# Chained expert-routed, conditionally mixed and low-rank-adapted dense layers over token tiles

A Trainium2 kernel in raw Bass, and a series of changes to it. Each change is traced through the code, then its result is given.

A setup phase runs 61 groups of matmuls that multiply 128-column blocks of `stat` by 512-column chunks of `mov`, each operand split into a rounded `hi` part and a remainder `lo`; the scalar engine writes the `hi` part of each product and the vector engine the `lo` part. The products go to the HBM tables `t2`, `t3` and `tu2` and to the SBUF operands `w` and `b03`, while `tu3` receives the split rows of `u3`. `tiles` then pipelines the 128-token tiles: step `i` runs the front half of tile `i` (dense product, router gates, expert term in `ps_y`) and the back half of tile `i - 1` (mixing, two adapter terms and bias through `ps_o`). The sync engine loads per-tile data, the pool engine places the chosen adapter columns, the tensor engine multiplies, and the scalar and vector engines round, subtract and gate. Every engine has its own instruction stream, and counting semaphores order the engines' uses of SBUF, PSUM and HBM against one another.

## The inputs

The reference program's inputs, by name, type and shape:

~~~text
x: float32 [64, 64, 1024]
itok_B_0_7: int32 [64]
itok_B_0_15: int32 [64]
itok_B_4_50: int32 [64]
itok_B_0_23: int32 [64]
L0_cond_W: float32 [1024, 1024]
L0_cond_Wr: float32 [8, 1024]
L0_cond_A: float32 [8, 16, 1024]
L0_cond_B: float32 [8, 1024, 16]
L1_cond_weights: float32 [16, 64, 64]
L2_cond_A: float32 [64, 1024, 16]
L2_cond_B: float32 [64, 16, 1024]
L3_cond_W: float32 [1024, 1024]
L3_cond_b: float32 [1024]
L3_cond_lora_As: float32 [32, 1024, 16]
L3_cond_lora_Bs: float32 [32, 16, 1024]
~~~

## The kernel

This version passes the check below.

~~~python
import numpy as np
import concourse.bass as bass
from concourse import mybir
from contextlib import ExitStack
P = 128
TOKENS = 128
HALF = 512
def at(i, n):
    return i == n
def build(nc, x, stat, mov, a0, wr, wc, u3, u2k, d3k, bias3, lang_ids, ids, out):
    F32, F32R, I32, U32 = mybir.dt.float32, mybir.dt.float32r, mybir.dt.int32, mybir.dt.uint32
    ACT = mybir.ActivationFunctionType
    ALU = mybir.AluOpType
    TILES, _, KB, _ = x.shape
    D = KB * P
    EXPERTS = wr.shape[2]
    TB = wc.shape[1]
    BT = TOKENS // TB
    RANK = u2k.shape[3]
    BR = BT * RANK
    ER = EXPERTS * RANK
    HL = ER + EXPERTS
    MD = 2 * BR
    NE2, NE3 = u2k.shape[0], d3k.shape[0]
    LANG_BIAS, SCALE0, SCALE3 = 5.0, 2.0, 2.0
    COND, AD2, AD3 = range(3)
    hi, lo = 0, 1
    PASSES = ((hi, hi), (lo, hi), (hi, lo))
    M0_BLOCKS, B0_BLOCK, U2_BLOCKS = list(range(KB)), KB, list(range(KB + 1, 2 * KB + 1))
    D_CHUNKS, M3_CHUNKS = (0, 1, 2), (3, 4)
    GROUPS = [(c, s) for c in D_CHUNKS for s in M0_BLOCKS + [B0_BLOCK]]
    GROUPS += [(c, s) for c in M3_CHUNKS for s in U2_BLOCKS + [B0_BLOCK] + M0_BLOCKS]
    G = len(GROUPS)
    FIRST = [min(g for g in range(G) if GROUPS[g][0] == c) for c in range(5)]
    LAST = [max(g for g in range(G) if GROUPS[g][0] == c) for c in range(5)]
    PER = HALF // RANK
    ROW = (KB + 1) * RANK
    RING, BANKS = 4, 4
    STORES = 8
    def stat_adds(g):
        return sum(GROUPS[n][1] in M0_BLOCKS for n in range(g + 1))
    def piece(c, k):
        return c * KB + k
    def has_identity(c, k):
        return c in M3_CHUNKS and k // (KB // 2) == c - M3_CHUNKS[0]
    def mov_adds(c, k):
        return sum(has_identity(n // KB, n % KB) for n in range(piece(c, k) + 1))
    def pieces_at(g):
        return [(c + 1, g - FIRST[c]) for c in range(4) if FIRST[c] <= g < FIRST[c] + KB]
    U3_FIRST, U3_UNITS = FIRST[2], 2 * NE3 * RANK // P
    def u3_at(g):
        return [g - U3_FIRST] if U3_FIRST <= g < U3_FIRST + U3_UNITS else []
    def tu_unit(g):
        c, s = GROUPS[g]
        return U3_UNITS + (c - M3_CHUNKS[0]) * KB + s - U2_BLOCKS[0]
    HL_AT = FIRST[3] + KB + 3
    MD_AT, M_AT, WCOLS = HL, HL + MD, HL + MD + D
    YCOLS = MD + D
    YB = WCOLS // 3
    Y = [slice(n * YB, (n + 1) * YB) for n in range(3)]
    YK = [slice(HL if n == 0 else 0, YB) for n in range(3)]
    YS = [slice(max(0, n * YB - HL), (n + 1) * YB - HL) for n in range(3)]
    OE = (0, 384, 736, YCOLS)
    O = [slice(a, b) for a, b in zip(OE, OE[1:])]
    OK = [slice(MD if n == 0 else 0, OE[n + 1] - OE[n]) for n in range(3)]
    OX = [slice(max(0, OE[n] - MD), OE[n + 1] - MD) for n in range(3)]
    t2 = nc.dram_tensor("t2", (NE2, P, 2 * ROW), F32R, kind="Internal").ap()
    t3 = nc.dram_tensor("t3", (NE3, P, 2 * ROW), F32R, kind="Internal").ap()
    tu2 = nc.dram_tensor("tu2", (NE2, 2, RANK, D), F32R, kind="Internal").ap()
    tu3 = nc.dram_tensor("tu3", (NE3, 2, RANK, D), F32R, kind="Internal").ap()
    ctx = ExitStack()
    with ctx:
        def sb(name, shape, dt=F32):
            return ctx.enter_context(nc.sbuf_tensor(name, shape, dt))
        def pair(name, shape):
            return [sb(f"{name}_hi", shape, F32R), sb(f"{name}_lo", shape, F32R)]
        def split_pair(name, shape):
            with nc.sbuf_tensor(f"{name}_raw", shape, F32) as raw:
                pass
            lower = sb(f"{name}_lo", shape, F32R)
            return raw, [sb(f"{name}_hi", shape, F32R), lower]
        with nc.sbuf_tensor("md_a", [P, PER, 2 * ROW], F32R) as md_a:
            pass
        w_hi = sb("w_hi", [P, KB, WCOLS], F32R)
        with nc.sbuf_tensor("md_b", [P, PER, 2 * ROW], F32R) as md_b:
            pass
        with nc.sbuf_tensor("w_raw", [P, KB, WCOLS], F32) as w_raw:
            pass
        w_lo = sb("w_lo", [P, KB, WCOLS], F32R)
        w = [w_hi, w_lo]
        mdst = [md_a, md_b, md_a]
        b03 = pair("b03", [P, YCOLS])
        with ExitStack() as chunks:
            def chunk(name):
                with nc.sbuf_tensor(f"{name}_raw", [P, KB, HALF], F32) as raw:
                    pass
                lower = chunks.enter_context(nc.sbuf_tensor(f"{name}_lo", [P, KB, HALF], F32R))
                upper = chunks.enter_context(nc.sbuf_tensor(f"{name}_hi", [P, KB, HALF], F32R))
                return raw, [upper, lower]
            raw_a, chunk_a = chunk("chunk_a")
            raw_b, chunk_b = chunk("chunk_b")
        mraw, mchunk = [raw_a, raw_b], [chunk_a, chunk_b]
        with ExitStack() as late:
            def late_sb(name, shape, dt=F32):
                return late.enter_context(nc.sbuf_tensor(name, shape, dt))
            y = [late_sb("y_hi", [P, YCOLS], F32R), late_sb("y_lo", [P, YCOLS], F32R)]
            up2 = late_sb("up2", [P, D], F32R)
            up3 = late_sb("up3", [P, D], F32R)
            outb = late_sb("outb", [P, D])
            bias_row = late_sb("bias_row", [P, D])
            late_bytes = (2 * YCOLS + 4 * D) * 4
        hole_a = sb("hole_a", [P, 2 * KB * HALF])
        assert late_bytes <= 2 * KB * HALF * 4
        with ExitStack() as early:
            def early_sb(name, shape, dt=F32):
                return early.enter_context(nc.sbuf_tensor(name, shape, dt))
            xraw, xT = [], []
            for par in (0, 1):
                with nc.sbuf_tensor(f"x{par}_raw", [P, KB, TOKENS], F32) as raw:
                    pass
                xraw.append(raw)
                lower = early_sb(f"x{par}_lo", [P, KB, TOKENS], F32R)
                xT.append([early_sb(f"x{par}_hi", [P, KB, TOKENS], F32R), lower])
            mdraw = early_sb("mdraw", [P, 2 * BT, 2 * ROW], F32R)
            u2raw = early_sb("u2raw", [P, BT, KB, RANK])
            d3raw = early_sb("d3raw", [P, BT, KB, RANK])
            u2s = early_sb("u2s", [P, KB, 2, BT, RANK], F32R)
            d3m = early_sb("d3m", [P, KB, 2, BT, RANK], F32R)
            early_bytes = (4 * KB * TOKENS + 2 * BT * 2 * ROW + 6 * BT * KB * RANK) * 4
        hole_b = sb("hole_b", [P, 2 * KB * HALF])
        assert early_bytes <= 2 * KB * HALF * 4
        sraw, st = [], []
        for n in range(RING):
            raw, both = split_pair(f"stat{n}", [P, KB, P])
            sraw.append(raw)
            st.append(both)
        rraw, rst = [], []
        for n in range(2):
            raw, both = split_pair(f"rows{n}", [P, HALF])
            rraw.append(raw)
            rst.append(both)
        ident = sb("ident", [P, P])
        mixraw = sb("mixraw", [P, P])
        mixid = sb("mixid", [P, P])
        mix = pair("mix", [P, P])
        ids_sb = sb("ids_sb", [1, 3 * TILES * BT], I32)
        lang_sb = sb("lang_sb", [P, TILES * BT], I32)
        lang_f = sb("lang_f", [P, TILES])
        iota_e = sb("iota_e", [P, EXPERTS])
        rbias = sb("rbias", [P, TILES, EXPERTS])
        repeat = sb("repeat", [2 * BR, BT, 2 * 2, RANK])
        is_lo = sb("is_lo", [P, 1])
        sign = sb("sign", [P, 1])
        va = sb("va", [2 * BR, BR])
        vsign = sb("vsign", [P, BR], F32R)
        udb = sb("udb", [P, BR], F32R)
        h2stack = sb("h2stack", [P, BT, 2, 2, RANK], F32R)
        h3stack = sb("h3stack", [P, BT, 2, 2, RANK], F32R)
        h2T = sb("h2T", [P, TOKENS], F32R)
        h3T = sb("h3T", [P, TOKENS], F32R)
        hg = sb("hg", [P, EXPERTS, RANK])
        hgT = pair("hgT", [P, TOKENS])
        lg = sb("lg", [P, EXPERTS])
        top = sb("top", [P, 8])
        topi = sb("topi", [P, 8], U32)
        topf = sb("topf", [P, 2])
        gdiff = sb("gdiff", [P, 1])
        gexp = sb("gexp", [P, 1])
        gden = sb("gden", [P, 1])
        grec = sb("grec", [P, 1])
        gw = sb("gw", [P, 2])
        gsel = sb("gsel", [P, 2, EXPERTS])
        gates = sb("gates", [P, EXPERTS])
        def bank(name):
            return ctx.enter_context(nc.psum_tensor(name, [P, HALF], F32))
        ps_y = [bank(f"ps_y{n}") for n in range(3)]
        ps_o = [bank(f"ps_o{n}") for n in range(3)]
        ps_t = bank("ps_t")
        ps_v = bank("ps_v")
        ps_hgT, ps_h2T, ps_h3T = ps_t[:, 0:TOKENS], ps_t[:, TOKENS:2 * TOKENS], ps_t[:, 2 * TOKENS:3 * TOKENS]
        ps_ud, ps_rep = ps_v[0:2 * BR, 0:2 * BR], ps_v[:, 2 * BR:3 * BR]
        ps_g = [*ps_o, ps_v]
        def sem(name):
            return ctx.enter_context(nc.semaphore(name))
        ld_stat = [sem(f"ld_stat{n}") for n in range(RING)]
        ld_mov = [[sem(f"ld_mov{n}_{k}") for k in range(KB)] for n in range(2)]
        ld_u3 = [sem(f"ld_u3{n}") for n in range(2)]
        ld_hl, ld_ids, ld_lang, ld_bias = map(sem, ("ld_hl", "ld_ids", "ld_lang", "ld_bias"))
        ld_x = [sem(f"ld_x{n}") for n in range(2)]
        ld_mix, ld_md, ld_ud, ld_up2, ld_up3 = map(sem, ("ld_mix", "ld_md", "ld_ud", "ld_up2", "ld_up3"))
        st_out = sem("st_out")
        st_md = [sem(f"st_md{c}") for c in D_CHUNKS]
        st_rows = [sem(f"st_rows{n}") for n in range(2)]
        pool_const, pool_stat, pool_mov, pool_md, pool_mb, pool_mix = map(
            sem, ("pool_const", "pool_stat", "pool_mov", "pool_md", "pool_mb", "pool_mix"))
        act_stat, act_mov, act_u3, act_ev, act_hl = map(sem, ("act_stat", "act_mov", "act_u3", "act_ev", "act_hl"))
        act_x, act_exp, act_ud, act_mix, act_h2T, act_hgT, act_h3T = map(
            sem, ("act_x", "act_exp", "act_ud", "act_mix", "act_h2T", "act_hgT", "act_h3T"))
        act_y = [sem(f"act_y{n}") for n in range(3)]
        dve_stat, dve_mov, dve_u3, dve_ev, dve_hl, dve_set = map(
            sem, ("dve_stat", "dve_mov", "dve_u3", "dve_ev", "dve_hl", "dve_set"))
        dve_x, dve_va, dve_vsign, dve_udb, dve_ud, dve_mix = map(
            sem, ("dve_x", "dve_va", "dve_vsign", "dve_udb", "dve_ud", "dve_mix"))
        dve_h2hi, dve_h2, dve_h3hi, dve_h3, dve_hgT = map(sem, ("dve_h2hi", "dve_h2", "dve_h3hi", "dve_h3", "dve_hgT"))
        dve_y = [sem(f"dve_y{n}") for n in range(3)]
        dve_out = [sem(f"dve_out{n}") for n in range(3)]
        dve_lg, dve_top, dve_diff, dve_topi, dve_topf, dve_gden, dve_grec, dve_gw0, dve_gw1, dve_gsel, dve_gates, dve_hg = map(
            sem, ("dve_lg", "dve_top", "dve_diff", "dve_topi", "dve_topf", "dve_gden", "dve_grec", "dve_gw0", "dve_gw1",
                  "dve_gsel", "dve_gates", "dve_hg"))
        pe_group, pe_hl, pe_y, pe_ud, pe_rep, pe_h, pe_mix, pe_h2T, pe_h3, pe_up2, pe_hgT, pe_h3T = map(
            sem, ("pe_group", "pe_hl", "pe_y", "pe_ud", "pe_rep", "pe_h", "pe_mix", "pe_h2T", "pe_h3", "pe_up2", "pe_hgT", "pe_h3T"))
        pe_x1 = [sem(f"pe_x1{n}") for n in range(3)]
        pe_out = [sem(f"pe_out{n}") for n in range(3)]
        CONSTS = 6
        SETS = BT + 6
        def tiles(engine, step):
            step(0, 0, True, False)
            step(1, 1, True, True)
            for j in range(1, TILES // 2 - 1):
                step(2 * j, 0, True, True)
                step(2 * j + 1, 1, True, True)
            step(TILES - 2, 0, True, True)
            step(TILES - 1, 1, True, True)
            step(TILES, 0, False, True)
        block = ctx.enter_context(nc.Block())
        @block.sync
        def _(sp):
            ids_at = ids_sb[:, :].rearrange("o (w t b) -> o w t b", w=3, b=BT)
            def load_stat(g):
                slot = g % RING
                if g >= RING:
                    sp.wait_ge(pe_group, g - RING + 1)
                sp.dma_start(sraw[slot][:, :, :], stat[GROUPS[g][1]]).then_inc(ld_stat[slot], 16)
            def load_piece(c, k):
                if c >= 2 and k == 0:
                    sp.wait_ge(pe_group, LAST[c - 2] + 1)
                sp.dma_start(mraw[c % 2][:, k, :], mov[c][:, k, :]).then_inc(ld_mov[c % 2][k], 16)
            def load_u3(u):
                if u >= 2:
                    sp.wait_ge(st_rows[u % 2], 32 * (u // 2))
                rows, cols = u // 2 * P, u % 2 * HALF
                sp.dma_start(rraw[u % 2][:, :], u3[rows:rows + P, cols:cols + HALF]).then_inc(ld_u3[u % 2], 16)
            def store_rows(table, q, e, h):
                n = P // RANK
                for part in (hi, lo):
                    sp.dma_start(table[e * n:(e + 1) * n, part, :, h * HALF:(h + 1) * HALF].bitcast(F32),
                                 rst[q % 2][part][:, :].bitcast(F32)).then_inc(st_rows[q % 2], 16)
            def store_md(c, n):
                if n == 0:
                    sp.wait_ge(dve_ev, LAST[c] + 1)
                table, first = (t2, c * PER) if c < 2 else (t3, 0)
                own = slice(n * PER // STORES, (n + 1) * PER // STORES)
                sp.dma_start(table[first + own.start:first + own.stop].rearrange("a p f -> p a f").bitcast(F32),
                             mdst[c][:, own, :].bitcast(F32)).then_inc(st_md[c], 16)
            load_stat(0)
            for k in range(KB):
                load_piece(0, k)
            for g in range(1, RING - 1):
                load_stat(g)
            sp.dma_start(lang_sb[:, :], lang_ids[None, :].to_broadcast([P, TILES * BT])).then_inc(ld_lang, 16)
            sp.dma_start(ids_sb[:, :], ids[None, :]).then_inc(ld_ids, 16)
            load_piece(1, 0)
            for g in range(G):
                if g + RING - 1 < G:
                    load_stat(g + RING - 1)
                for c, k in pieces_at(g + 1):
                    load_piece(c, k)
                for u in u3_at(g):
                    load_u3(u)
                for u in u3_at(g - 1):
                    sp.wait_ge(dve_u3, u + 1)
                    store_rows(tu3, u, u // 2, u % 2)
                if g >= 2 and GROUPS[g - 2][1] in U2_BLOCKS:
                    c, s = GROUPS[g - 2]
                    sp.wait_ge(dve_ev, g - 1)
                    store_rows(tu2, tu_unit(g - 2), s - U2_BLOCKS[0], c - M3_CHUNKS[0])
                for c in D_CHUNKS:
                    if LAST[c] + 2 <= g < LAST[c] + 2 + STORES:
                        store_md(c, g - LAST[c] - 2)
                if g == HL_AT - 2:
                    for made in D_CHUNKS:
                        sp.wait_ge(st_md[made], 16 * STORES)
                    sp.dma_start(w_raw[:, :, 0:ER], a0).then_inc(ld_hl, 16)
                    sp.dma_start(w_raw[:, :, ER:HL], wr).then_inc(ld_hl, 16)
            def load_x(t, par):
                if not at(t, 0) and not at(t, 1):
                    sp.wait_ge(pe_y, t - 1)
                sp.dma_start(xraw[par][:, :, :], x[t]).then_inc(ld_x[par], 16)
            def index(which, t, b, n):
                return sp.value_load(ids_at[0:1, which, t, b:b + 1], min_val=0, max_val=n - 1)
            def load_md(t):
                chosen = [(t2, index(AD2, t, b, NE2)) for b in range(BT)] + [(t3, index(AD3, t, b, NE3)) for b in range(BT)]
                if not at(t, 0):
                    sp.wait_ge(pool_mb, t)
                for q, (table, e) in enumerate(chosen):
                    sp.dma_start(mdraw[:, q, :].bitcast(F32), table[e].bitcast(F32)).then_inc(ld_md, 16)
            def load_mix(t):
                chosen = [index(COND, t, b, wc.shape[0]) for b in range(BT)]
                if not at(t, 0):
                    sp.wait_ge(pool_mix, t)
                for b in range(BT):
                    own = slice(b * TB, (b + 1) * TB)
                    sp.dma_start(mixraw[own, own], wc[chosen[b]]).then_inc(ld_mix, 16)
            def load_ud(t):
                chosen2 = [index(AD2, t, b, NE2) for b in range(BT)]
                chosen3 = [index(AD3, t, b, NE3) for b in range(BT)]
                if not at(t, 0):
                    sp.wait_ge(dve_ud, 2 * t)
                for b in range(BT):
                    sp.dma_start(u2raw[:, b, :, :], u2k[chosen2[b]]).then_inc(ld_ud, 16)
                    sp.dma_start(d3raw[:, b, :, :], d3k[chosen3[b]]).then_inc(ld_ud, 16)
            def load_up(t, which, n, table, up, used, arrived):
                chosen = [index(which, t, b, n) for b in range(BT)]
                if not at(t, 0):
                    sp.wait_ge(used, t)
                for b in range(BT):
                    twice = table[chosen[b]].rearrange("h r c -> (h r) c")[None].to_broadcast([2, 2 * RANK, D])
                    sp.dma_start(up[b * 2 * BR:(b + 1) * 2 * BR, :].bitcast(F32), twice.bitcast(F32)).then_inc(arrived, 16)
            sp.wait_ge(pool_const, CONSTS)
            sp.wait_ge(ld_ids, 16)
            sp.wait_ge(pe_group, LAST[3] + 1)
            load_x(0, 0)
            load_md(0)
            load_x(1, 1)
            sp.wait_ge(st_rows[0], 32 * 12)
            sp.wait_ge(st_rows[1], 32 * 12)
            sp.wait_ge(pe_group, G)
            sp.dma_start(bias_row[:, :], bias3[None, :].to_broadcast([P, D])).then_inc(ld_bias, 16)
            def step(i, par, front, back):
                f, b = i, i - 1
                if front and not at(i, TILES - 1) and not at(i, 0):
                    load_x(f + 1, 1 - par)
                if back:
                    load_up(b, AD2, NE2, tu2, up2, pe_up2, ld_up2)
                    load_up(b, AD3, NE3, tu3, up3, pe_out[2], ld_up3)
                if front and not at(i, TILES - 1):
                    load_md(f + 1)
                if front:
                    load_mix(f)
                    load_ud(f)
                if back:
                    for n in range(3):
                        sp.wait_ge(dve_out[n], b + 1)
                    sp.dma_start(out[b], outb[:, :]).then_inc(st_out, 16)
            tiles(sp, step)
            sp.wait_ge(st_out, 16 * TILES)
        @block.gpsimd
        def _(pool):
            nc.gpsimd.memset(ident[:, :], 0.0).then_inc(pool_const, 1)
            pool.wait_ge(pool_const, 1)
            nc.gpsimd.affine_select(out=ident[:, :], in_=ident[:, :], compare_op=ALU.not_equal, fill=1.0, base=0,
                                    pattern=[[-1, P]], channel_multiplier=1).then_inc(pool_const, 1)
            nc.gpsimd.memset(mixraw[:, :], 0.0).then_inc(pool_const, 1)
            nc.gpsimd.iota(iota_e[:, :], pattern=[[1, EXPERTS]], base=0, channel_multiplier=0,
                           allow_small_or_imprecise_dtypes=True).then_inc(pool_const, 1)
            nc.gpsimd.memset(h2stack[:, :, :, :, :].rearrange("p b e h r -> p (b e h r)").bitcast(F32), 0.0).then_inc(pool_const, 1)
            nc.gpsimd.memset(h3stack[:, :, :, :, :].rearrange("p b e h r -> p (b e h r)").bitcast(F32), 0.0).then_inc(pool_const, 1)
            pool.wait_ge(pool_const, CONSTS)
            def stat_identity(g):
                s = GROUPS[g][1]
                if s in M0_BLOCKS:
                    raw = sraw[g % RING]
                    pool.wait_ge(ld_stat[g % RING], 16 * (g // RING + 1))
                    nc.gpsimd.tensor_tensor(out=raw[:, s, :], in0=raw[:, s, :], in1=ident[:, :], op=ALU.add).then_inc(pool_stat, 1)
            def mov_identity(c, k):
                if has_identity(c, k):
                    own = mraw[c % 2][:, k, k % (KB // 2) * P:(k % (KB // 2) + 1) * P]
                    pool.wait_ge(ld_mov[c % 2][k], 16 * (c // 2 + 1))
                    nc.gpsimd.tensor_tensor(out=own, in0=own, in1=ident[:, :], op=ALU.add).then_inc(pool_mov, 1)
            for g in range(3):
                stat_identity(g)
            for g in range(G):
                for c, k in pieces_at(g):
                    mov_identity(c, k)
                if g + 3 < G:
                    stat_identity(g + 3)
            def place_w(t):
                pool.wait_ge(ld_md, 16 * 2 * BT * (t + 1))
                if at(t, 0):
                    for made in D_CHUNKS:
                        pool.wait_ge(st_md[made], 16 * STORES)
                else:
                    pool.wait_ge(pe_hl, t)
                for part in (hi, lo):
                    rows = mdraw[:, :, part * ROW:part * ROW + KB * RANK]
                    last = nc.gpsimd.tensor_copy(w[part][:, :, MD_AT:M_AT].rearrange("p k (q r) -> p k q r", r=RANK),
                                                 rows.rearrange("p q (k r) -> p k q r", r=RANK))
                last.then_inc(pool_md, 1)
            def place_b(t):
                if not at(t, 0):
                    pool.wait_ge(pe_x1[0], t)
                for part in (hi, lo):
                    rows = mdraw[:, :, part * ROW + KB * RANK:(part + 1) * ROW]
                    last = nc.gpsimd.tensor_copy(b03[part][:, 0:MD].rearrange("p (q r) -> p q r", r=RANK), rows)
                last.then_inc(pool_mb, 1)
            def mix_identity(t):
                pool.wait_ge(ld_mix, 16 * BT * (t + 1))
                if not at(t, 0):
                    pool.wait_ge(dve_mix, t)
                nc.gpsimd.tensor_tensor(out=mixid[:, :], in0=mixraw[:, :], in1=ident[:, :], op=ALU.add).then_inc(pool_mix, 1)
            place_w(0)
            place_b(0)
            def step(i, par, front, back):
                if front:
                    mix_identity(i)
                    if not at(i, TILES - 1):
                        place_w(i + 1)
                        place_b(i + 1)
            tiles(pool, step)
        @block.scalar
        def _(act):
            def round_to(dst, src):
                return nc.scalar.activation(dst, src, ACT.Copy)
            def stat_hi(g):
                if GROUPS[g][1] in M0_BLOCKS:
                    act.wait_ge(pool_stat, stat_adds(g))
                else:
                    act.wait_ge(ld_stat[g % RING], 16 * (g // RING + 1))
                round_to(st[g % RING][hi][:, :, :], sraw[g % RING][:, :, :]).then_inc(act_stat, 1)
            def piece_hi(c, k):
                if has_identity(c, k):
                    act.wait_ge(pool_mov, mov_adds(c, k))
                else:
                    act.wait_ge(ld_mov[c % 2][k], 16 * (c // 2 + 1))
                round_to(mchunk[c % 2][hi][:, k, :], mraw[c % 2][:, k, :]).then_inc(act_mov, 1)
            def u3_hi(u):
                act.wait_ge(ld_u3[u % 2], 16 * (u // 2 + 1))
                round_to(rst[u % 2][hi][:, :], rraw[u % 2][:, :]).then_inc(act_u3, 1)
            def group_hi(g):
                c, s = GROUPS[g]
                act.wait_ge(pe_group, g + 1)
                src = ps_g[g % BANKS][:, :]
                if c in D_CHUNKS:
                    if c == 2 and g == FIRST[2]:
                        act.wait_ge(st_md[0], 16 * STORES)
                    dst = mdst[c][:, :, s * RANK:(s + 1) * RANK]
                    src = src.rearrange("p (a r) -> p a r", r=RANK)
                elif s in U2_BLOCKS:
                    q = tu_unit(g)
                    act.wait_ge(st_rows[q % 2], 32 * (q // 2))
                    dst = rst[q % 2][hi][:, :]
                elif s == B0_BLOCK:
                    h = c - M3_CHUNKS[0]
                    dst = b03[hi][:, MD + h * HALF:MD + (h + 1) * HALF]
                else:
                    h = c - M3_CHUNKS[0]
                    for made in D_CHUNKS:
                        act.wait_ge(st_md[made], 16 * STORES)
                    dst = w[hi][:, s, M_AT + h * HALF:M_AT + (h + 1) * HALF]
                round_to(dst, src).then_inc(act_ev, 1)
            stat_hi(0)
            for k in range(KB):
                piece_hi(0, k)
            stat_hi(1)
            for g in range(G):
                if g >= 1:
                    group_hi(g - 1)
                if g + 2 < G:
                    stat_hi(g + 2)
                for c, k in pieces_at(g):
                    piece_hi(c, k)
                for u in u3_at(g):
                    u3_hi(u)
                if g == HL_AT:
                    act.wait_ge(ld_hl, 32)
                    round_to(w[hi][:, :, 0:HL], w_raw[:, :, 0:HL]).then_inc(act_hl, 1)
            def x_hi(t, par):
                act.wait_ge(ld_x[par], 16 * (t // 2 + 1))
                round_to(xT[par][hi][:, :, :], xraw[par][:, :, :]).then_inc(act_x, 1)
            x_hi(0, 0)
            group_hi(G - 1)
            def step(i, par, front, back):
                f, b = i, i - 1
                if front and not at(i, TILES - 1):
                    x_hi(f + 1, 1 - par)
                if front:
                    act.wait_ge(dve_diff, f + 1)
                    nc.scalar.activation(gexp[:, :], gdiff[:, :], ACT.Exp).then_inc(act_exp, 1)
                    act.wait_ge(ld_ud, 16 * 2 * BT * (f + 1))
                    if not at(i, 0):
                        act.wait_ge(pe_ud, f)
                    for dst, raw in ((u2s, u2raw), (d3m, d3raw)):
                        round_to(dst[:, :, hi, :, :].rearrange("p k b r -> p b k r"), raw[:, :, :, :]).then_inc(act_ud, 1)
                    act.wait_ge(pool_mix, f + 1)
                    if not at(i, 0):
                        act.wait_ge(pe_mix, f)
                    round_to(mix[hi][:, :], mixid[:, :]).then_inc(act_mix, 1)
                if back:
                    act.wait_ge(pe_h2T, b + 1)
                    round_to(h2T[:, :], ps_h2T).then_inc(act_h2T, 1)
                if front:
                    act.wait_ge(pe_hgT, f + 1)
                    round_to(hgT[hi][:, :], ps_hgT).then_inc(act_hgT, 1)
                for n in range(3):
                    if front:
                        act.wait_ge(pe_x1[n], f + 1)
                        round_to(y[hi][:, YS[n]], ps_y[n][:, YK[n]]).then_inc(act_y[n], 1)
                    if back and n == 0:
                        act.wait_ge(pe_h3T, b + 1)
                        round_to(h3T[:, :], ps_h3T).then_inc(act_h3T, 1)
            tiles(act, step)
        @block.vector
        def _(dve):
            def rest(dst, src, rounded):
                return nc.vector.tensor_tensor(out=dst, in0=src, in1=rounded.bitcast(F32), op=ALU.subtract)
            def stat_lo(g):
                dve.wait_ge(act_stat, g + 1)
                rest(st[g % RING][lo][:, :, :], sraw[g % RING][:, :, :], st[g % RING][hi][:, :, :]).then_inc(dve_stat, 1)
            def piece_lo(c, k):
                dve.wait_ge(act_mov, piece(c, k) + 1)
                rest(mchunk[c % 2][lo][:, k, :], mraw[c % 2][:, k, :], mchunk[c % 2][hi][:, k, :]).then_inc(dve_mov, 1)
            def u3_lo(u):
                dve.wait_ge(act_u3, u + 1)
                rest(rst[u % 2][lo][:, :], rraw[u % 2][:, :], rst[u % 2][hi][:, :]).then_inc(dve_u3, 1)
            def group_lo(g):
                c, s = GROUPS[g]
                dve.wait_ge(act_ev, g + 1)
                src = ps_g[g % BANKS][:, :]
                if c in D_CHUNKS:
                    dst = mdst[c][:, :, ROW + s * RANK:ROW + (s + 1) * RANK]
                    upper = mdst[c][:, :, s * RANK:(s + 1) * RANK]
                    src = src.rearrange("p (a r) -> p a r", r=RANK)
                elif s in U2_BLOCKS:
                    q = tu_unit(g)
                    dst, upper = rst[q % 2][lo][:, :], rst[q % 2][hi][:, :]
                elif s == B0_BLOCK:
                    h = c - M3_CHUNKS[0]
                    own = slice(MD + h * HALF, MD + (h + 1) * HALF)
                    dst, upper = b03[lo][:, own], b03[hi][:, own]
                else:
                    h = c - M3_CHUNKS[0]
                    own = slice(M_AT + h * HALF, M_AT + (h + 1) * HALF)
                    dst, upper = w[lo][:, s, own], w[hi][:, s, own]
                rest(dst, src, upper).then_inc(dve_ev, 1)
            stat_lo(0)
            for k in range(KB):
                piece_lo(0, k)
            stat_lo(1)
            dve.wait_ge(ld_lang, 16)
            dve.wait_ge(pool_const, CONSTS)
            lang_at = lang_sb[:, :].rearrange("p (t b) -> p b t", b=BT)
            for b in range(BT):
                rows = slice(b * TB, (b + 1) * TB)
                nc.vector.tensor_copy(lang_f[rows, :], lang_at[rows, b, :]).then_inc(dve_set, 1)
            dve.wait_ge(dve_set, BT)
            nc.vector.tensor_tensor(out=rbias[:, :, :], in0=lang_f[:, :, None].to_broadcast([P, TILES, EXPERTS]),
                                    in1=iota_e[:, None, :].to_broadcast([P, TILES, EXPERTS]), op=ALU.is_equal).then_inc(dve_set, 1)
            dve.wait_ge(dve_set, BT + 1)
            nc.vector.tensor_scalar(rbias[:, :, :], rbias[:, :, :], LANG_BIAS, None, ALU.mult).then_inc(dve_set, 1)
            pick = [ident[0:2 * BR, part * BR:(part + 1) * BR].rearrange("p (b r) -> p b r", b=BT)[:, :, None, :]
                    .to_broadcast([2 * BR, BT, 4, RANK]) for part in (hi, lo)]
            nc.vector.tensor_tensor(out=repeat[:, :, :, :], in0=pick[0], in1=pick[1], op=ALU.add).then_inc(dve_set, 1)
            bands = ident[:, :].rearrange("p (q h r) -> p q h r", h=2, r=RANK)
            nc.vector.tensor_reduce(is_lo[:, :], bands[:, :, 1, :], mybir.AxisListType.XY, ALU.add).then_inc(dve_set, 1)
            dve.wait_ge(dve_set, BT + 4)
            nc.vector.tensor_scalar(sign[:, :], is_lo[:, :], -2.0, 1.0, ALU.mult, ALU.add).then_inc(dve_set, 1)
            dve.wait_ge(dve_set, BT + 5)
            for g in range(G):
                if g >= 1:
                    group_lo(g - 1)
                if g + 2 < G:
                    stat_lo(g + 2)
                for c, k in pieces_at(g):
                    piece_lo(c, k)
                for u in u3_at(g):
                    u3_lo(u)
                if g == HL_AT:
                    dve.wait_ge(act_hl, 1)
                    rest(w[lo][:, :, 0:HL], w_raw[:, :, 0:HL], w[hi][:, :, 0:HL]).then_inc(dve_hl, 1)
            def x_lo(t, par):
                dve.wait_ge(act_x, t + 1)
                rest(xT[par][lo][:, :, :], xraw[par][:, :, :], xT[par][hi][:, :, :]).then_inc(dve_x, 1)
            def stack(rows, b, cols, stacked, scale, made_hi, made, t):
                src = ps_o[0][rows, cols][:, None, :].to_broadcast([TB, 2, RANK])
                nc.vector.tensor_scalar(stacked[rows, b, 0, :, :], src, scale, None, ALU.mult).then_inc(made_hi, 1)
                dve.wait_ge(made_hi, BT * t + b + 1)
                nc.vector.scalar_tensor_tensor(out=stacked[rows, b, 1, :, :], in0=src, scalar=scale,
                                               in1=stacked[rows, b, 0, :, :].bitcast(F32), op0=ALU.mult,
                                               op1=ALU.subtract).then_inc(made, 1)
            def gate(t):
                dve.wait_ge(pe_hl, t + 1)
                nc.vector.tensor_tensor(out=lg[:, :], in0=ps_y[0][:, ER:HL], in1=rbias[:, t, :], op=ALU.add).then_inc(dve_lg, 1)
                dve.wait_ge(dve_lg, t + 1)
                nc.vector.max(top[:, :], lg[:, :]).then_inc(dve_top, 1)
                dve.wait_ge(dve_top, t + 1)
                nc.vector.tensor_tensor(out=gdiff[:, :], in0=top[:, 1:2], in1=top[:, 0:1], op=ALU.subtract).then_inc(dve_diff, 1)
                nc.vector.max_index(topi[:, :], top[:, :], lg[:, :]).then_inc(dve_topi, 1)
                dve.wait_ge(dve_topi, t + 1)
                nc.vector.tensor_copy(topf[:, :], topi[:, 0:2]).then_inc(dve_topf, 1)
                dve.wait_ge(dve_topf, t + 1)
                dve.wait_ge(act_exp, t + 1)
                nc.vector.tensor_scalar(gden[:, :], gexp[:, :], 1.0, None, ALU.add).then_inc(dve_gden, 1)
                dve.wait_ge(dve_gden, t + 1)
                nc.vector.reciprocal(grec[:, :], gden[:, :]).then_inc(dve_grec, 1)
                dve.wait_ge(dve_grec, t + 1)
                nc.vector.tensor_scalar(gw[:, 0:1], grec[:, :], SCALE0, None, ALU.mult).then_inc(dve_gw0, 1)
                dve.wait_ge(dve_gw0, t + 1)
                nc.vector.tensor_scalar(gw[:, 1:2], gexp[:, :], gw[:, 0:1], None, ALU.mult).then_inc(dve_gw1, 1)
                dve.wait_ge(dve_gw1, t + 1)
                for j in range(2):
                    nc.vector.tensor_scalar(gsel[:, j, :], iota_e[:, :], topf[:, j:j + 1], gw[:, j:j + 1],
                                            ALU.is_equal, ALU.mult).then_inc(dve_gsel, 1)
                dve.wait_ge(dve_gsel, 2 * t + 2)
                nc.vector.tensor_tensor(out=gates[:, :], in0=gsel[:, 0, :], in1=gsel[:, 1, :], op=ALU.add).then_inc(dve_gates, 1)
                dve.wait_ge(dve_gates, t + 1)
                nc.vector.tensor_tensor(out=hg[:, :, :], in0=ps_y[0][:, 0:ER].rearrange("p (e r) -> p e r", r=RANK),
                                        in1=gates[:, :, None].to_broadcast([P, EXPERTS, RANK]), op=ALU.mult).then_inc(dve_hg, 1)
            x_lo(0, 0)
            group_lo(G - 1)
            def step(i, par, front, back):
                f, b = i, i - 1
                if front and not at(i, TILES - 1):
                    x_lo(f + 1, 1 - par)
                if back:
                    dve.wait_ge(pe_ud, b + 1)
                    nc.vector.tensor_copy(va[:, :], ps_ud[:, 0:BR]).then_inc(dve_va, 1)
                    dve.wait_ge(dve_va, 2 * b + 1)
                    nc.vector.tensor_tensor(out=va[:, :], in0=ps_ud[:, BR:2 * BR], in1=va[:, :], op=ALU.add).then_inc(dve_va, 1)
                    dve.wait_ge(pe_h, b + 1)
                    for own in range(BT):
                        stack(slice(own * TB, (own + 1) * TB), own, slice(own * RANK, (own + 1) * RANK), h2stack, 1.0,
                              dve_h2hi, dve_h2, b)
                    dve.wait_ge(pe_rep, b + 1)
                    nc.vector.tensor_scalar(vsign[:, :], ps_rep, sign[:, 0:1], None, ALU.mult).then_inc(dve_vsign, 1)
                    dve.wait_ge(dve_vsign, b + 1)
                    nc.vector.scalar_tensor_tensor(out=udb[:, :], in0=ps_rep, scalar=is_lo[:, 0:1], in1=vsign[:, :].bitcast(F32),
                                                   op0=ALU.mult, op1=ALU.add).then_inc(dve_udb, 1)
                if front:
                    gate(f)
                    for n, (dst, raw) in enumerate(((u2s, u2raw), (d3m, d3raw))):
                        dve.wait_ge(act_ud, 2 * f + n + 1)
                        rest(dst[:, :, lo, :, :].rearrange("p k b r -> p b k r"), raw[:, :, :, :],
                             dst[:, :, hi, :, :].rearrange("p k b r -> p b k r")).then_inc(dve_ud, 1)
                    dve.wait_ge(act_mix, f + 1)
                    rest(mix[lo][:, :], mixid[:, :], mix[hi][:, :]).then_inc(dve_mix, 1)
                if back:
                    dve.wait_ge(pe_h3, b + 1)
                    for own in range(BT):
                        stack(slice(own * TB, (own + 1) * TB), own, slice(BR + own * RANK, BR + (own + 1) * RANK), h3stack, SCALE3,
                              dve_h3hi, dve_h3, b)
                if front:
                    dve.wait_ge(act_hgT, f + 1)
                    rest(hgT[lo][:, :], ps_hgT, hgT[hi][:, :]).then_inc(dve_hgT, 1)
                    for n in range(3):
                        dve.wait_ge(act_y[n], f + 1)
                        rest(y[lo][:, YS[n]], ps_y[n][:, YK[n]], y[hi][:, YS[n]]).then_inc(dve_y[n], 1)
                if back:
                    if at(b, 0):
                        dve.wait_ge(ld_bias, 16)
                    else:
                        dve.wait_ge(st_out, 16 * b)
                    for n in range(3):
                        dve.wait_ge(pe_out[n], b + 1)
                        nc.vector.tensor_tensor(out=outb[:, OX[n]], in0=ps_o[n][:, OK[n]], in1=bias_row[:, OX[n]],
                                                op=ALU.add).then_inc(dve_out[n], 1)
            tiles(dve, step)
        @block.tensor
        def _(pe):
            WARM_UP = 17
            pe.wait_ge(pool_const, 2)
            for _ in range(WARM_UP):
                nc.tensor.matmul(ps_t[:, 0:P], ident[:, :], ident[:, :], start=True, stop=True)
            for g in range(G):
                c, s = GROUPS[g]
                pe.wait_ge(dve_stat, g + 1)
                if g >= BANKS:
                    pe.wait_ge(dve_ev, g - BANKS + 1)
                if g == FIRST[c] and c > 0:
                    pe.wait_ge(dve_mov, piece(c, KB - 1) + 1)
                for k in range(KB):
                    if g == 0:
                        pe.wait_ge(dve_mov, k + 1)
                    for m, (a, v) in enumerate(PASSES):
                        last = nc.tensor.matmul(ps_g[g % BANKS][:, :], st[g % RING][a][:, k, :], mchunk[c % 2][v][:, k, :],
                                                start=k == 0 and m == 0, stop=k == KB - 1 and m == len(PASSES) - 1)
                last.then_inc(pe_group, 1)
            def dense(n, par, ks):
                for k in ks:
                    for m, (a, c) in enumerate(PASSES):
                        last = nc.tensor.matmul(ps_y[n][:, 0:YB], xT[par][a][:, k, :], w[c][:, k, Y[n]],
                                                start=k == 0 and m == 0, stop=k == KB - 1 and m == len(PASSES) - 1)
                return last
            def experts(n):
                for m, (a, c) in enumerate(PASSES):
                    last = nc.tensor.matmul(ps_y[n][:, YK[n]], hgT[a][:, :], b03[c][:, YS[n]],
                                            start=False, stop=m == len(PASSES) - 1, skip_group_check=True)
                last.then_inc(pe_x1[n], 1)
            def mixed(n):
                for m, (a, c) in enumerate(PASSES):
                    last = nc.tensor.matmul(ps_o[n][:, 0:O[n].stop - O[n].start], mix[a][:, :], y[c][:, O[n]],
                                            start=m == 0, stop=m == len(PASSES) - 1)
                return last
            def step(i, par, front, back):
                f, b = i, i - 1
                if front:
                    pe.wait_ge(dve_x, f + 1)
                    pe.wait_ge(pool_md, f + 1)
                    if at(i, 0):
                        pe.wait_ge(dve_hl, 1)
                        pe.wait_ge(dve_ev, LAST[3] + 1)
                        pe.wait_ge(dve_set, SETS - 1)
                    else:
                        pe.wait_ge(dve_y[0], f)
                    dense(0, par, range(KB)).then_inc(pe_hl, 1)
                if back:
                    pe.wait_ge(dve_ud, 2 * b + 2)
                    if at(b, 0):
                        pe.wait_ge(dve_ev, G)
                    for k in range(KB):
                        last = nc.tensor.matmul(ps_ud, u2s[:, k, :, :, :].rearrange("p h b r -> p (h b r)"),
                                                d3m[:, k, :, :, :].rearrange("p h b r -> p (h b r)"), start=k == 0, stop=k == KB - 1)
                    last.then_inc(pe_ud, 1)
                    pe.wait_ge(dve_mix, b + 1)
                    for n in range(3):
                        if n < 2:
                            pe.wait_ge(dve_y[n + 1], b + 1)
                        if at(b, 0):
                            pe.wait_ge(dve_ev, G)
                        else:
                            pe.wait_ge(dve_out[n], b)
                        last = mixed(n)
                        if n == 0:
                            last.then_inc(pe_h, 1)
                    last.then_inc(pe_mix, 1)
                    pe.wait_ge(dve_va, 2 * b + 2)
                    nc.tensor.matmul(ps_rep, repeat[:, :, :, :].rearrange("p b q r -> p (b q r)"), va[:, :],
                                     start=True, stop=True).then_inc(pe_rep, 1)
                if front:
                    if at(i, 0):
                        pe.wait_ge(dve_ev, G)
                    else:
                        pe.wait_ge(dve_y[1], f)
                    dense(1, par, range(KB))
                if back:
                    pe.wait_ge(dve_h2, BT * b + BT)
                    nc.tensor.transpose(ps_h2T, h2stack[:, :, :, :, :].rearrange("p b e h r -> p (b e h r)").bitcast(F32),
                                        ident[:, :]).then_inc(pe_h2T, 1)
                if front:
                    if not at(i, 0):
                        pe.wait_ge(dve_y[2], f)
                    dense(2, par, range(KB // 2))
                if back:
                    pe.wait_ge(act_h2T, b + 1)
                    pe.wait_ge(ld_up2, 16 * BT * (b + 1))
                    nc.tensor.matmul(ps_o[0][:, OK[0]], h2T[:, :], up2[:, OX[0]], start=False, stop=True, skip_group_check=True)
                    pe.wait_ge(dve_udb, b + 1)
                    nc.tensor.matmul(ps_o[0][:, BR:2 * BR], h2T[:, :], udb[:, :], start=False, stop=True,
                                     skip_group_check=True).then_inc(pe_h3, 1)
                    for n in (1, 2):
                        last = nc.tensor.matmul(ps_o[n][:, OK[n]], h2T[:, :], up2[:, OX[n]], start=False, stop=True,
                                                skip_group_check=True)
                    last.then_inc(pe_up2, 1)
                if front:
                    pe.wait_ge(dve_hg, f + 1)
                    nc.tensor.transpose(ps_hgT, hg[:, :, :].rearrange("p e r -> p (e r)"), ident[:, :]).then_inc(pe_hgT, 1)
                    dense(2, par, range(KB // 2, KB)).then_inc(pe_y, 1)
                    pe.wait_ge(dve_hgT, f + 1)
                    pe.wait_ge(pool_mb, f + 1)
                    experts(0)
                if back:
                    pe.wait_ge(dve_h3, BT * b + BT)
                    nc.tensor.transpose(ps_h3T, h3stack[:, :, :, :, :].rearrange("p b e h r -> p (b e h r)").bitcast(F32),
                                        ident[:, :]).then_inc(pe_h3T, 1)
                if front:
                    experts(1)
                    experts(2)
                if back:
                    pe.wait_ge(act_h3T, b + 1)
                    pe.wait_ge(ld_up3, 16 * BT * (b + 1))
                    for n in range(3):
                        nc.tensor.matmul(ps_o[n][:, OK[n]], h3T[:, :], up3[:, OX[n]], start=False, stop=True,
                                         skip_group_check=True).then_inc(pe_out[n], 1)
            tiles(pe, step)
def kernel(x, itok_B_0_7, itok_B_0_15, itok_B_4_50, itok_B_0_23, L0_cond_W, L0_cond_Wr, L0_cond_A, L0_cond_B,
           L1_cond_weights, L2_cond_A, L2_cond_B, L3_cond_W, L3_cond_b, L3_cond_lora_As, L3_cond_lora_Bs):
    import concourse.bacc as bacc
    from concourse.bass_utils import run_bass_kernel_spmd
    def a(v):
        return np.asarray(v)
    def contiguous(v):
        return np.ascontiguousarray(v)
    B, S, D = x.shape
    KB, TILES = D // P, B * S // TOKENS
    def by_block(m):
        m = a(m)
        m = m.reshape(m.shape[:-2] + (KB, P, m.shape[-1]))
        return contiguous(np.swapaxes(m, -3, -2))
    def cut(m, n):
        m = by_block(m)
        return contiguous(np.moveaxis(m.reshape(P, KB, -1, n), 2, 0))
    E, R, _ = L0_cond_A.shape
    arrays = {
        "x": by_block(np.swapaxes(a(x).reshape(TILES, TOKENS, D), 1, 2)),
        "stat": np.concatenate([
            cut(a(L0_cond_W), P),
            cut(a(L0_cond_B).transpose(1, 0, 2).reshape(D, E * R), P),
            cut(a(L2_cond_A).transpose(1, 0, 2).reshape(D, -1), P)]),
        "mov": np.concatenate([
            cut(a(L2_cond_B).transpose(2, 0, 1).reshape(D, -1), HALF),
            cut(a(L3_cond_lora_As).transpose(1, 0, 2).reshape(D, -1), HALF),
            cut(a(L3_cond_W).T, HALF)]),
        "a0": by_block(a(L0_cond_A).reshape(E * R, D).T),
        "wr": by_block(a(L0_cond_Wr).T),
        "wc": contiguous(a(L1_cond_weights)),
        "u3": contiguous(a(L3_cond_lora_Bs).reshape(-1, D)),
        "u2k": by_block(a(L2_cond_A)),
        "d3k": by_block(a(L3_cond_lora_As)),
        "bias3": contiguous(a(L3_cond_b)),
        "lang_ids": contiguous(a(itok_B_0_7)),
        "ids": np.concatenate([a(itok_B_0_15), a(itok_B_4_50), a(itok_B_0_23)]),
    }
    nc = bacc.Bacc("TRN2", target_bir_lowering=False, num_devices=1)
    args = [nc.dram_tensor(n, v.shape, mybir.dt.from_np(v.dtype), kind="ExternalInput").ap() for n, v in arrays.items()]
    out = nc.dram_tensor("out", (TILES, TOKENS, D), mybir.dt.float32, kind="ExternalOutput").ap()
    build(nc, *args, out)
    r = run_bass_kernel_spmd(nc, [arrays], core_ids=[0])
    return r.results[0]["out"].reshape(B, S, D)
~~~

## The check

Each version is built for the chip and then run in the instruction-level simulator with its race detector on. The run must end, and the outputs must be finite and agree with the reference within bounds. A version can fail by a data race (a PSUM bank conflict among them), a semaphore race, a deadlock, NaN or inf, wrong values, a read of memory that it has not written, or a refusal by the build. The simulator fills memory that was never written with NaN and refuses most reads of bytes that still belong to an earlier tile.

## Change 1, to the kernel above

~~~diff
--- before.py
+++ after.py
@@ -191,8 +191,8 @@
         st_out = sem("st_out")
         st_md = [sem(f"st_md{c}") for c in D_CHUNKS]
         st_rows = [sem(f"st_rows{n}") for n in range(2)]
-        pool_const, pool_stat, pool_mov, pool_md, pool_mb, pool_mix = map(
-            sem, ("pool_const", "pool_stat", "pool_mov", "pool_md", "pool_mb", "pool_mix"))
+        pool_const, pool_stat, pool_mov, pool_md, pool_mix = map(
+            sem, ("pool_const", "pool_stat", "pool_mov", "pool_md", "pool_mix"))
         act_stat, act_mov, act_u3, act_ev, act_hl = map(sem, ("act_stat", "act_mov", "act_u3", "act_ev", "act_hl"))
         act_x, act_exp, act_ud, act_mix, act_h2T, act_hgT, act_h3T = map(
             sem, ("act_x", "act_exp", "act_ud", "act_mix", "act_h2T", "act_hgT", "act_h3T"))
@@ -291,7 +291,7 @@
             def load_md(t):
                 chosen = [(t2, index(AD2, t, b, NE2)) for b in range(BT)] + [(t3, index(AD3, t, b, NE3)) for b in range(BT)]
                 if not at(t, 0):
-                    sp.wait_ge(pool_mb, t)
+                    sp.wait_ge(pool_md, t)
                 for q, (table, e) in enumerate(chosen):
                     sp.dma_start(mdraw[:, q, :].bitcast(F32), table[e].bitcast(F32)).then_inc(ld_md, 16)
             def load_mix(t):
@@ -374,38 +374,31 @@
                     mov_identity(c, k)
                 if g + 3 < G:
                     stat_identity(g + 3)
-            def place_w(t):
+            def place_md(t):
                 pool.wait_ge(ld_md, 16 * 2 * BT * (t + 1))
                 if at(t, 0):
                     for made in D_CHUNKS:
                         pool.wait_ge(st_md[made], 16 * STORES)
                 else:
                     pool.wait_ge(pe_hl, t)
-                for part in (hi, lo):
-                    rows = mdraw[:, :, part * ROW:part * ROW + KB * RANK]
-                    last = nc.gpsimd.tensor_copy(w[part][:, :, MD_AT:M_AT].rearrange("p k (q r) -> p k q r", r=RANK),
-                                                 rows.rearrange("p q (k r) -> p k q r", r=RANK))
-                last.then_inc(pool_md, 1)
-            def place_b(t):
-                if not at(t, 0):
                     pool.wait_ge(pe_x1[0], t)
                 for part in (hi, lo):
-                    rows = mdraw[:, :, part * ROW + KB * RANK:(part + 1) * ROW]
-                    last = nc.gpsimd.tensor_copy(b03[part][:, 0:MD].rearrange("p (q r) -> p q r", r=RANK), rows)
-                last.then_inc(pool_mb, 1)
+                    rows = mdraw[:, :, part * ROW:(part + 1) * ROW]
+                    nc.gpsimd.tensor_copy(w[part][:, :, MD_AT:M_AT].rearrange("p k (q r) -> p k q r", r=RANK),
+                                          rows[:, :, 0:KB * RANK].rearrange("p q (k r) -> p k q r", r=RANK))
+                    last = nc.gpsimd.tensor_copy(b03[part][:, 0:MD].rearrange("p (q r) -> p q r", r=RANK), rows[:, :, KB * RANK:ROW])
+                last.then_inc(pool_md, 1)
             def mix_identity(t):
                 pool.wait_ge(ld_mix, 16 * BT * (t + 1))
                 if not at(t, 0):
                     pool.wait_ge(dve_mix, t)
                 nc.gpsimd.tensor_tensor(out=mixid[:, :], in0=mixraw[:, :], in1=ident[:, :], op=ALU.add).then_inc(pool_mix, 1)
-            place_w(0)
-            place_b(0)
+            place_md(0)
             def step(i, par, front, back):
                 if front:
                     mix_identity(i)
                     if not at(i, TILES - 1):
-                        place_w(i + 1)
-                        place_b(i + 1)
+                        place_md(i + 1)
             tiles(pool, step)
         @block.scalar
         def _(act):
@@ -741,12 +734,11 @@
                     dense(2, par, range(KB // 2))
                 if back:
                     pe.wait_ge(act_h2T, b + 1)
-                    pe.wait_ge(ld_up2, 16 * BT * (b + 1))
-                    nc.tensor.matmul(ps_o[0][:, OK[0]], h2T[:, :], up2[:, OX[0]], start=False, stop=True, skip_group_check=True)
                     pe.wait_ge(dve_udb, b + 1)
                     nc.tensor.matmul(ps_o[0][:, BR:2 * BR], h2T[:, :], udb[:, :], start=False, stop=True,
                                      skip_group_check=True).then_inc(pe_h3, 1)
-                    for n in (1, 2):
+                    pe.wait_ge(ld_up2, 16 * BT * (b + 1))
+                    for n in range(3):
                         last = nc.tensor.matmul(ps_o[n][:, OK[n]], h2T[:, :], up2[:, OX[n]], start=False, stop=True,
                                                 skip_group_check=True)
                     last.then_inc(pe_up2, 1)
@@ -755,7 +747,6 @@
                     nc.tensor.transpose(ps_hgT, hg[:, :, :].rearrange("p e r -> p (e r)"), ident[:, :]).then_inc(pe_hgT, 1)
                     dense(2, par, range(KB // 2, KB)).then_inc(pe_y, 1)
                     pe.wait_ge(dve_hgT, f + 1)
-                    pe.wait_ge(pool_mb, f + 1)
                     experts(0)
                 if back:
                     pe.wait_ge(dve_h3, BT * b + BT)
~~~

The change merges `place_w` and `place_b` into `place_md`, signalled by `pool_md` alone, and issues the `up2` matmul into `ps_o[0]` after the `udb` matmul that increments `pe_h3`. Two things are to be checked: whether `pool_md` orders every access to `w`, `b03` and `mdraw` without a cycle of waits, and whether the `up2` matmul into `ps_o[0]` is safe beside the vector engine's `h3stack` reads of that bank.

`place_md(t)` fills the `MD` columns of `w`, which only `dense(0)` reads, and `b03[part][:, 0:MD]`, which only `experts(0)` reads. `pool_md` rises on the fourth copy. `dense(0)` of tile `t` waits for `t + 1`, `experts(0)` follows it on the same queue, and `load_md(t)` waits for `t`. The wait on `pe_x1[0]` at `t` needs tile `t - 1`, whose `experts(0)` needs `place_md(t - 1)` and, through `hgT`, `mix_identity(t - 1)`, both earlier on the pool engine's queue. The merge is ordered and closes no circle.

With `BR` 32 and `MD` 64, the `udb` matmul writes columns 32 to 63 of `ps_o[0]` and increments `pe_h3`. The `up2` matmul now follows, writes columns 64 to 383 and waits only on `ld_up2`. On `pe_h3` the vector engine's `stack` reads `ps_o[0][rows, cols]` for `h3stack`, from column 32. The tensor engine waits on `dve_h3` only later, before `ps_h3T`. `ps_o[0]` is one 2 KiB bank, and the Trainium skill's page "PSUM — Partial Sum Buffer" says two engines in one bank and quadrant collide even at disjoint columns. This read and write race.

Verdict: it fails with a data race.

Result: the version failed with a data race.

~~~text
PsumBankConflict: PSUM bank conflict (core 0): DVE READ(ps_o0) and the earlier PE WRITE(ps_o0) both use PSUM bank 3, partitions 0-31, and nothing orders them: the earlier instruction is PE instruction #1644 and engine DVE is only synchronized with PE instructions through #1643. Two engines may not access one 2048-byte PSUM bank within the same 32-partition quadrant at the same time, reads included and whether or not their bytes overlap (here partitions 0-127 on PE and 0-63 on DVE): the bank is one single-ported RAM per partition and the hardware does not arbitrate. On trn2 the NEFF runs to completion and NRT reports TRAINIUM_NC_ERROR_TYPE_PSUM_COLLISION (NRT_EXEC_COMPLETED_WITH_ERR, code 1004), a colliding read can return corrupted data and a colliding Activation or DVE write is mostly dropped; measured for every pairing of a PE write, an Activation read or write and a DVE read or write in one block, clean across quadrants and across banks. Order the two with a semaphore wait, or put them on different banks. (neuron-cc's scheduler fences such pairs, in a pass concourse does not run; Tile serializes the accesses to each PSUM bank.)
[cut]
~~~

## Change 2, to the kernel above

~~~diff
--- before.py
+++ after.py
@@ -741,8 +741,6 @@
                     dense(2, par, range(KB // 2))
                 if back:
                     pe.wait_ge(act_h2T, b + 1)
-                    pe.wait_ge(ld_up2, 16 * BT * (b + 1))
-                    nc.tensor.matmul(ps_o[0][:, OK[0]], h2T[:, :], up2[:, OX[0]], start=False, stop=True, skip_group_check=True)
                     pe.wait_ge(dve_udb, b + 1)
                     nc.tensor.matmul(ps_o[0][:, BR:2 * BR], h2T[:, :], udb[:, :], start=False, stop=True,
                                      skip_group_check=True).then_inc(pe_h3, 1)
~~~

The change removes the tensor engine's wait on `ld_up2` and the `up2` matmul into `ps_o[0]` that followed it, leaving the loop over `(1, 2)` as it stands. Two things are to be checked: whether `ps_o[0][:, OK[0]]` receives every term of its output before `pe_out[0]`, and whether each remaining read of `up2` is ordered after the loads that `ld_up2` counts.

`mixed(0)` writes columns 0 to 383 of `ps_o[0]`, and `h3T` times `up3` later adds to `OK[0]`, columns 64 to 383. The `up2` loop covers only `(1, 2)`, so no line adds `h2T` times `up2[:, OX[0]]`. Output columns 0 to 319 lose a term, an error that shows only when finished outputs are compared.

`load_up` fills `up2` with two DMAs per tile counted on `ld_up2`, and no engine waits on `ld_up2` now. In a step with a front half, the scalar engine waits on `ld_ud` before it makes `act_h2T`. Those loads are issued after the `up2` loads and use all 16 engines; the Trainium skill's page "DMA: Bandwidth & Descriptors" says an increment lands after every earlier write of its engine, which orders `up2` there.

`step(TILES, 0, False, True)` has no front half. Its `act_h2T` and `dve_udb` rest on no load issued after `load_up(TILES - 1, ...)`. The `n = 1` matmul therefore reads `up2` unordered against the writes still filling it. This race is met during execution, before any comparison.

Verdict: it fails with a data race.

Result: the version failed with a data race.

~~~text
RaceCondition: Single-core race (core 0)
READ(up2) without proper synchronization with prior op WRITE(up2) that updates ld_up2 to 1008, but this READ only waited on ld_up2 >= 0. The prior op is SDMA packets on HWDGE queue of SP (qSPDynamicHW) engines 0,1 (#693 on engine 0).
Prior Instruction I-6918 :  SP DMACopy out=[dt.float32@up2_set:[[1024, 64], [1, 1], [1, 1024]], R64[SP_bcreg0_lo:SP_bcreg0_hi]] in=[dt.float32@tu2_set:R[SP_tmp_6916][[0, 2], [1024, 32], [1, 1024]], R64[SP_bcreg0_lo:SP_bcreg0_hi]] queue=qSPDynamicHW mode=Copy oob_is_err=True cce_op=AluOpType.bypass single_packet=False ant_dge_precooked=False  update:S[ld_up2]+=16
[cut]
~~~

## Change 3, to the kernel above

~~~diff
--- before.py
+++ after.py
@@ -191,8 +191,8 @@
         st_out = sem("st_out")
         st_md = [sem(f"st_md{c}") for c in D_CHUNKS]
         st_rows = [sem(f"st_rows{n}") for n in range(2)]
-        pool_const, pool_stat, pool_mov, pool_md, pool_mb, pool_mix = map(
-            sem, ("pool_const", "pool_stat", "pool_mov", "pool_md", "pool_mb", "pool_mix"))
+        pool_const, pool_stat, pool_mov, pool_md, pool_mix = map(
+            sem, ("pool_const", "pool_stat", "pool_mov", "pool_md", "pool_mix"))
         act_stat, act_mov, act_u3, act_ev, act_hl = map(sem, ("act_stat", "act_mov", "act_u3", "act_ev", "act_hl"))
         act_x, act_exp, act_ud, act_mix, act_h2T, act_hgT, act_h3T = map(
             sem, ("act_x", "act_exp", "act_ud", "act_mix", "act_h2T", "act_hgT", "act_h3T"))
@@ -291,7 +291,7 @@
             def load_md(t):
                 chosen = [(t2, index(AD2, t, b, NE2)) for b in range(BT)] + [(t3, index(AD3, t, b, NE3)) for b in range(BT)]
                 if not at(t, 0):
-                    sp.wait_ge(pool_mb, t)
+                    sp.wait_ge(pool_md, t)
                 for q, (table, e) in enumerate(chosen):
                     sp.dma_start(mdraw[:, q, :].bitcast(F32), table[e].bitcast(F32)).then_inc(ld_md, 16)
             def load_mix(t):
@@ -374,38 +374,31 @@
                     mov_identity(c, k)
                 if g + 3 < G:
                     stat_identity(g + 3)
-            def place_w(t):
+            def place_md(t):
                 pool.wait_ge(ld_md, 16 * 2 * BT * (t + 1))
                 if at(t, 0):
                     for made in D_CHUNKS:
                         pool.wait_ge(st_md[made], 16 * STORES)
                 else:
                     pool.wait_ge(pe_hl, t)
-                for part in (hi, lo):
-                    rows = mdraw[:, :, part * ROW:part * ROW + KB * RANK]
-                    last = nc.gpsimd.tensor_copy(w[part][:, :, MD_AT:M_AT].rearrange("p k (q r) -> p k q r", r=RANK),
-                                                 rows.rearrange("p q (k r) -> p k q r", r=RANK))
-                last.then_inc(pool_md, 1)
-            def place_b(t):
-                if not at(t, 0):
                     pool.wait_ge(pe_x1[0], t)
                 for part in (hi, lo):
-                    rows = mdraw[:, :, part * ROW + KB * RANK:(part + 1) * ROW]
-                    last = nc.gpsimd.tensor_copy(b03[part][:, 0:MD].rearrange("p (q r) -> p q r", r=RANK), rows)
-                last.then_inc(pool_mb, 1)
+                    rows = mdraw[:, :, part * ROW:(part + 1) * ROW]
+                    nc.gpsimd.tensor_copy(w[part][:, :, MD_AT:M_AT].rearrange("p k (q r) -> p k q r", r=RANK),
+                                          rows[:, :, 0:KB * RANK].rearrange("p q (k r) -> p k q r", r=RANK))
+                    last = nc.gpsimd.tensor_copy(b03[part][:, 0:MD].rearrange("p (q r) -> p q r", r=RANK), rows[:, :, KB * RANK:ROW])
+                last.then_inc(pool_md, 1)
             def mix_identity(t):
                 pool.wait_ge(ld_mix, 16 * BT * (t + 1))
                 if not at(t, 0):
                     pool.wait_ge(dve_mix, t)
                 nc.gpsimd.tensor_tensor(out=mixid[:, :], in0=mixraw[:, :], in1=ident[:, :], op=ALU.add).then_inc(pool_mix, 1)
-            place_w(0)
-            place_b(0)
+            place_md(0)
             def step(i, par, front, back):
                 if front:
                     mix_identity(i)
                     if not at(i, TILES - 1):
-                        place_w(i + 1)
-                        place_b(i + 1)
+                        place_md(i + 1)
             tiles(pool, step)
         @block.scalar
         def _(act):
@@ -755,7 +748,6 @@
                     nc.tensor.transpose(ps_hgT, hg[:, :, :].rearrange("p e r -> p (e r)"), ident[:, :]).then_inc(pe_hgT, 1)
                     dense(2, par, range(KB // 2, KB)).then_inc(pe_y, 1)
                     pe.wait_ge(dve_hgT, f + 1)
-                    pe.wait_ge(pool_mb, f + 1)
                     experts(0)
                 if back:
                     pe.wait_ge(dve_h3, BT * b + BT)
~~~

The change merges `place_w` and `place_b` into `place_md`, which waits on both `pe_hl` and `pe_x1[0]` and signals all four copies through `pool_md`, and drops `pool_mb`. Two things are to be checked: whether the wait on `pe_x1[0]` ahead of the `w` copies closes no cycle with `dense(0)`, and whether one `pool_md` increment covers every use of `w`, `b03` and `mdraw`.

In step `i` the pool engine runs `mix_identity(i)` and then `place_md(i + 1)`, which waits for `pe_hl` and `pe_x1[0]` at `i + 1`. `experts(0)` of tile `i` supplies the latter. It needs `pool_md` at `i + 1`, made by `place_md(i)`. Its `hgT` path passes the scalar engine's wait on `pool_mix` at `i + 1`, made by `mix_identity(i)`, already ahead. `load_mix(i)` stands behind `load_md(i + 1)`, whose wait on `pool_md` is again met by `place_md(i)`. `dense(0)` of tile `i + 1` follows `experts(0)` of tile `i` on its queue, so no cycle closes.

The increment sits on the fourth copy. By the Trainium skill's page "GPSIMD Engine Reference", each core finishes its share of one instruction before the next, and completion needs all eight cores, so it covers all four copies. `dense(0)` waits for `pool_md`, and `experts(0)`, the only reader of `b03[c][:, 0:MD]`, comes behind it. Rewrites wait for both readers through `pe_hl` and `pe_x1[0]`. `load_md(t)` refills `mdraw` only at `pool_md` of `t`, after its last reader. Every use stays ordered.

Verdict: it passes the check.

Result: the version passed the check.
